# A change to a kernel

A Trainium2 kernel in Tile. Each change is traced through the code before it is run; then its result is given, and at the end why.

## The inputs

From the reference program:

~~~python
kernel_name = 'mk_gnn_preln_d1_gnn_r8_ca77dd'
_drawn_inputs = setup_inputs
def setup_inputs(seed: int=0):
    np.random.seed(seed)
    _w = jnp.asarray
    def _rec_inputs():
        import jax
        import jax.numpy as jnp
        _gk = jax.random.key(seed)
        x = -0.000202 + 1 * jax.random.normal(jax.random.fold_in(_gk, 1), (6250, 128), jnp.float32)
        src = jax.random.randint(jax.random.fold_in(_gk, 2), (200000,), 0, 6250, jnp.int32)
        dst = jnp.minimum((6250 * jax.random.uniform(jax.random.fold_in(_gk, 3), (200000,)) ** 2.0).astype(jnp.int32), 49999)
        _o = jnp.argsort(dst, stable=True)
        src = src[_o]
        dst = dst[_o]
        edge_attr_20 = jax.random.uniform(jax.random.fold_in(_gk, 11), (200000, 20), jnp.float32, 0.0, 1)
        edge_weight1 = jax.random.uniform(jax.random.fold_in(_gk, 13), (200000, 1), jnp.float32, 0.0, 1)
        return (x, src, dst, edge_attr_20, edge_weight1)
    x, src, dst, edge_attr_20, edge_weight1 = _rec_inputs()
    def _L0_gnn_setup():
        import jax, jax.numpy as jnp
        import numpy as np
        N_ATOMS = 6250
        N_PAIRS = 200000
        F = 128
        NF = 128
        RBF = 20
        LOG2 = float(np.log(2.0))
        def shifted_softplus(x):
            return jax.nn.softplus(x) - LOG2
        key = jax.random.key(seed)
        ks = jax.random.split(key, 12)
        inv = lambda n: 1.0 / np.sqrt(n)
        return {'atomic_embedding': jax.random.normal(ks[0], (N_ATOMS, F), jnp.float32), 'pair_indices': jax.random.randint(ks[1], (2, N_PAIRS), 0, N_ATOMS, jnp.int32), 'f_ij': jax.random.uniform(ks[2], (N_PAIRS, RBF), jnp.float32), 'f_ij_cutoff': jax.random.uniform(ks[3], (N_PAIRS, 1), jnp.float32), 'W_in': jax.random.normal(ks[4], (F, NF), jnp.float32) * inv(F), 'W_f1': jax.random.normal(ks[5], (RBF, NF), jnp.float32) * inv(RBF), 'b_f1': jnp.zeros((NF,), jnp.float32), 'W_f2': jax.random.normal(ks[6], (NF, NF), jnp.float32) * inv(NF), 'b_f2': jnp.zeros((NF,), jnp.float32), 'W_o1': jax.random.normal(ks[7], (NF, F), jnp.float32) * inv(NF), 'b_o1': jnp.zeros((F,), jnp.float32), 'W_o2': jax.random.normal(ks[8], (F, F), jnp.float32) * inv(F), 'b_o2': jnp.zeros((F,), jnp.float32)}
    _L0_gnn_all = _L0_gnn_setup()
    _L0_gnn_in = {k: v for k, v in _L0_gnn_all.items() if k in ('W_in', 'W_f1', 'b_f1', 'W_f2', 'b_f2', 'W_o1', 'b_o1', 'W_o2', 'b_o2')}
    del _L0_gnn_all
    return {'x': x, 'src': src, 'dst': dst, 'edge_attr_20': edge_attr_20, 'edge_weight1': edge_weight1, 'L0_gnn_W_in': _L0_gnn_in['W_in'], 'L0_gnn_W_f1': _L0_gnn_in['W_f1'], 'L0_gnn_b_f1': _L0_gnn_in['b_f1'], 'L0_gnn_W_f2': _L0_gnn_in['W_f2'], 'L0_gnn_b_f2': _L0_gnn_in['b_f2'], 'L0_gnn_W_o1': _L0_gnn_in['W_o1'], 'L0_gnn_b_o1': _L0_gnn_in['b_o1'], 'L0_gnn_W_o2': _L0_gnn_in['W_o2'], 'L0_gnn_b_o2': _L0_gnn_in['b_o2']}
def setup_inputs(seed=0):
    import zlib
    import numpy as np
    out = dict(_drawn_inputs(seed))
    spreads = {'L0_gnn_b_f1': (0.0, 0.1),
     'L0_gnn_b_f2': (0.0, 0.1),
     'L0_gnn_b_o1': (0.0, 0.1),
     'L0_gnn_b_o2': (0.0, 0.1)}
    factors = {}
    for name, (base, spread) in spreads.items():
        noise = np.random.default_rng([zlib.crc32(name.encode()), seed]).standard_normal(out[name].shape)
        drawn = base * np.exp(spread * noise) if base else spread * noise
        out[name] = jnp.asarray(drawn.astype(out[name].dtype))
    for name, factor in factors.items():
        out[name] = (out[name] * factor).astype(out[name].dtype)
    return out
~~~

## The kernel

This version passes the check below. Parts that the changes do not touch are left out, as marked.

~~~python
from contextlib import ExitStack
import concourse.bass as bass
import concourse.tile as tile
from concourse import mybir
from concourse._compat import with_exitstack
F32 = mybir.dt.float32
BF16 = mybir.dt.bfloat16
I32 = mybir.dt.int32
I16 = mybir.dt.int16
F16 = mybir.dt.float16
AF = mybir.ActivationFunctionType
ALU = mybir.AluOpType
AX = mybir.AxisListType
PSUM = bass.MemoryType.PSUM
DRAM = bass.MemoryType.DRAM
SP = mybir.EngineType.SP
EPS = 1e-5
P = 128
SC = 1024
SEG = 512
GRP = 16
CAP = 32
# ... lines 23 to 29 stand in the diff
RLAST = 2
RKQ = 8
ULAG = 7
AT = {
    "pm": (1, "D2"), "rem1": (2, "DM"), "rem2": (2, "DR"), "ext": (2, "AX"), "p0": (3, "PE2"), "p1": (3, "PE2"),
    "p2": (4, "PE1"), "p3": (4, "PE1"), "o0": (4, "A0"), "o1": (4, "A0"), "o2": (5, "L"), "o3": (5, "A0"), "rg0": (4, "A1"), "rg1": (5, "A1"),
    "over_pe": (1, "PE1"), "over_out": (1, "PE1"), "over_idx": (5, "DM"), "over_dg": (6, "L"), "over_row": (6, "PE2"),
    "over_eq": (1, "D0"), "over_sum": (8, "PE2"), "over_copy": (1, "A0"), "over_ji": (2, "DM"), "over_int": (3, "AX"),
    "so0": (-4, "D2"), "so1": (-2, "D2"), "so2": (-1, "DR"), "evac": (1, "DM"), "unit": (0, "PE2"), "rk_group": (-6, "DR"),
    "rk_local": (-2, "D2"), "rk_count": (-5, "PE2"), "rk_own": (-4, "D0"), "rk_over": (-2, "PE2"), "rk_slot": (-1, "D1"),
    "stat": (-1, "DR"), "rs0": (0, "AX"), "norm": (0, "D2"), "tp": (1, "PE2"), "relu": (2, "AE"), "mm": (2, "PE1"),
    "x1": (3, "L"), "rm": (3, "D0"), "x2": (3, "A2"), "x3": (4, "DR"), "fmax": (-4, "D2"), "f1": (0, "A1"),
    "f2": (0, "D2"), "f3": (1, "A2"), "f4": (1, "D2"), "l_eq": (1, "DM"), "l_count": (2, "PE2"), "l_dup": (1, "D0"),
    "l_scan": (1, "D1"), "l_before": (1, "PE2"), "l_index": (1, "D0"), "l_id": (2, "DR"), "l_place": (4, "PE2"),
    "l_take": (1, "D0"), "l_dg": (0, "AE"), "l_same": (1, "D0"), "l_sum": (1, "PE2"), "l_copy": (1, "L"),
    "l_ji": (1, "DM"), "l_int": (4, "L"),
}
UCLASS = 0
LSHIFT = 0
MAGIC = 12582912.0
BIG = 1024
SW = 16
LEARLY = 12
LLAG = 12
LASTLAG = 5
LCAP = 7
LZERO = (9, 11, 13, 41)
PW = 387
MW = 388
PREP_GAP = 9
TAIL_AHEAD = 5
WIN = 21
WSEG = 256
HB = 64
NR = 3 * WIN
NACC = 4
FPARTS = ((0, 3), (3, 2), (5, 1))
CQ = 16
EARLY_N = 256
ZMAX = 60.0
@with_exitstack
def tile_gnn(ctx: ExitStack, tc: tile.TileContext, x, fB, cT, srcT, srcr, srci, dstr, win_, wf1, wf2, bias, bo1c, wo1,
             wo2, consts, ident, cmap, out, n_edges):
    nc = tc.nc
    N = out.shape[0]
    NP = x.shape[0]
    NB, RB, BE = fB.shape
    EP = NB * BE
    KF = 6 * RB
    K1 = KF + 3
    FE = RB * BE // P
    NSC = EP // SC
    HALF = NSC // 2
    spread = big(NSC)
    NCH = -(-n_edges // P)
    NQ = -(-NCH // 4)
    NPT = NP // P
    groups = node_groups(NP)
    tgroups = [(g * 512, min(4, (NP - g * 512) // P)) for g in range(-(-NP // 512))]
    NG = len(groups)
    caps = base_caps(NP, NSC)
    ACC_R = NP + P
    GN = NP // GRP
    ZR = 10 if ACC_R % 10 == 0 else 1
    ZEARLY = 3
    K1_END, K2_END, K3_END = 0, 12, 100
    Z2, Z3 = [0, 1, 1, 2, 2, 3, 3, 3, 3, 3], range(14, 44, 3)
    mpq = sorted_quads(NQ)
    mpi = {q: n for n, q in enumerate(mpq)}
    rounds = unit_rounds(mpq)
    uslots = unit_slots(rounds)
    units = {i for us in uslots for i in us}
    mbufs = [max(len(qs) + sum(q > qs[-1] and q + 4 <= us[2 * j + 1] for q in mpq) for qs, us in zip(rounds, uslots))
             for j in range(2)]
    splain = [q for q in range(NQ) if q not in mpi]
    plain = {q: n for n, q in enumerate(splain)}
    NS = len(splain)
    SR = -(-NS // 2)
    LB, LE = listed(NS) if spread else (0, 0)
    CE = min(128, EP // P) if spread else EP // P
# ... lines 110 to 131 left out
    wk = edge.enter_context(tc.tile_pool(name="wk", bufs=2))
    sp_ = edge.enter_context(tc.tile_pool(name="sp", bufs=4))
    ps = edge.enter_context(tc.tile_pool(name="ps", bufs=2, space=PSUM))
# ... lines 135 to 163 left out
    iotw = cp.tile([P, GN // 2 + SLOTS], F16, name="iot")
    iot = iotw[:, GN // 2:]
# ... lines 166 to 244 left out
        hps = ps.tile([P, 4, P], F32, tag="B", name="hps", bufs=4)
# ... lines 246 to 255 left out
        xps = ps.tile([P, 4, P], F32, tag="B", name="xps", bufs=4)
# ... lines 257 to 384 left out
        t = ps.tile([P, 512], F32, tag="B", name="lcnt", bufs=4)
# ... lines 386 to 407 left out
        t = ps.tile([P, 512], F32, tag="B", name="lpre", bufs=4)
# ... lines 409 to 419 left out
        nc.vector.tensor_scalar(bad, row, float(P), None, op0=ALU.is_gt)
# ... lines 421 to 443 left out
        t = ps.tile([P, 512], F32, tag="B", name="lid", bufs=4)
# ... lines 445 to 457 left out
    def l_start(j):
        mp["L", j] = {"so": idl[:, j:j + 1]}
# ... lines 460 to 468 left out
        t = ps.tile([P, 512], F32, tag="B", name="lsum", bufs=4)
# ... lines 470 to 522 left out
            pp = ps.tile([P, 2, 256], F32, tag="B", name="pp", bufs=4)
# ... lines 524 to 573 left out
    def rank_group(r):
        qs = mpq[RKQ * r:RKQ * r + RKQ]
        nc4 = 4 * len(qs)
        srcf = wk.tile([P, 4 * RKQ], F32, tag="srcf", name="srcf", bufs=1)
        o = 4 * (NS + RKQ * r)
        nc.vector.tensor_scalar(srcf[:, :nc4], srcT_sb[:, o:o + nc4], float(GN // 2), None, op0=ALU.subtract)
        srcf = srcf[:, :nc4]
        cnt = wk.tile([P, 4 * RKQ], F32, tag="cnt", name="cnt", bufs=1)[:, :nc4]
        nc.vector.tensor_scalar(cnt, srcf, 1.0 / GN, 0.5 / GN, op0=ALU.mult, op1=ALU.add)
# ... lines 583 to 587 left out
        rk[r] = {"G": G[:, :nc4], "n": nc4, "qs": qs, "srcf": srcf, "cnt": cnt}
    def rank_local(r):
        nc4 = rk[r]["n"]
        ext = exts[r % 2]
        nc.vector.scalar_tensor_tensor(ext[:, :nc4, 1], rk[r]["cnt"], float(-GN), rk[r]["srcf"], op0=ALU.mult,
# ... lines 593 to 612 left out
        t = ps.tile([P, 512], F32, tag="B", name="rkp", bufs=4)
# ... lines 614 to 618 left out
        nc.vector.tensor_reduce(rank, rk[r]["ps"][:, :n * GRP].rearrange("p (x g) -> p x g", g=GRP), axis=AX.X,
                                op=ALU.max)
# ... lines 621 to 624 left out
        t = ps.tile([P, 512], F32, tag="B", name="rko", bufs=4)
# ... lines 626 to 657 left out
        pt = mp[q]["pt"]
        a = pt[:, :, (k - 1) * P:k * P]
        nc.vector.tensor_tensor(pt[:, :, k * P:(k + 1) * P], a, high(a), op=ALU.subtract)
        if k == 2:
            del st[q]
    def part_ext(q):
        r, j = divmod(mpi[q], RKQ)
        nc.scalar.copy(mp[q]["pt"][:, :, 3 * P:MW], rk[r]["ext"][:, 4 * j:4 * j + 4])
    def permute(q, k):
        h, s = divmod(k, 2)
        t = ps.tile([P, 512], F32, tag="B", name="pq", bufs=4)
        for c in (2 * h, 2 * h + 1):
            nc.tensor.matmul(t[:, :MW], mp[q]["pm"][:, c, s * P:(s + 1) * P], high(mp[q]["pt"][:, c:c + 1, :MW])[:, 0],
                             start=(c == 2 * h), stop=(c == 2 * h + 1))
        mp[q]["q", k] = t
    def perm_out(q, k):
        h, s = divmod(k, 2)
        if s == 0:
            mp[q]["sg", h] = wk.tile([P, 2, MW], BF16, tag="eq", name="sg", bufs=3)
        nc.scalar.copy(mp[q]["sg", h][:, s], mp[q].pop(("q", k))[:, :MW])
    def regroup(q, h):
        sg = mp[q].pop(("sg", h))
        for j in range(2):
            if h == 0:
                mp[q]["ms", j] = wk.tile([P, 2, MW], BF16, tag=f"ms{j}", name="mst", bufs=mbufs[j])
            nc.sync.dma_start(mp[q]["ms", j][h::2].rearrange("p s f -> p (s f)"),
                              sg[j * HB:(j + 1) * HB].rearrange("p s f -> p (s f)"))
    def over_pe(q):
        qs = mpq[mpi[q] // 2 * 2:mpi[q] + 1]
        t = ps.tile([P, 512], F32, tag="B", name="po", bufs=4)
        for p in qs:
            for c in range(4):
                nc.tensor.matmul(t[:, :PW], mp[p]["pm"][:, c, GRP * BCAP:], high(mp[p]["pt"][:, c:c + 1, :PW])[:, 0],
                                 start=(p == qs[0] and c == 0), stop=(p == q and c == 3))
        mp[q]["po"] = t
    def over_out(q):
        nc.scalar.copy(mos[mpi[q] // 2 % 2][:, :PW], mp[q].pop("po")[:, :PW])
    def over_idx(q):
        mo = mos[mpi[q] // 2 % 2]
        so = sp_.tile([P, 1], F32, tag="ovs", name="ovs", bufs=5)
        nc.vector.scalar_tensor_tensor(so, mo[:, PW - 1:PW], float(GN), mo[:, PW - 2:PW - 1], op0=ALU.mult, op1=ALU.add)
        mp[q]["so"] = so
    def over_dg(q):
        jd = sp_.tile([P, 2], F32, tag="ojd", name="ojd", bufs=5)
        nc.scalar.activation(jd[:, 0:1], mp[q]["so"], AF.Identity, bias=off)
        mp[q]["jd"] = jd
    def over_row(q):
        t = ps.tile([P, 512], F32, tag="B", name="orow", bufs=4)
        if q in mpi:
            mo = mos[mpi[q] // 2 % 2]
            for k in range(2):
                nc.tensor.matmul(t[:, :P], mo[:, PW - 2 + k:PW - 1 + k].to_broadcast([P, P]), unit2[:, k],
                                 start=(k == 0), stop=(k == 1))
        else:
            nc.tensor.matmul(t[:, :P], onesf, mp[q]["dg"], start=True, stop=True)
        mp[q]["row"] = t
    def over_eq(q):
        eq = wk.tile([P, P], BF16, tag="oeq", name="oeq", bufs=1)
        nc.vector.tensor_scalar(eq, mp[q].pop("row")[:, :P], mp[q]["so"], None, op0=ALU.is_equal)
        mp[q]["eq"] = eq
    def over_sum(q):
        t = ps.tile([P, 512], F32, tag="B", name="osum", bufs=4)
        mo = mos[mpi[q] // 2 % 2]
        nc.tensor.matmul(t[:, :P + 4], mp[q]["eq"], mo[:, 2 * P:], start=True, stop=False)
        nc.tensor.matmul(t[:, :P], mp[q]["eq"], mo[:, P:2 * P], start=False, stop=False)
        nc.tensor.matmul(t[:, :P], mp[q]["eq"], mo[:, :P], start=False, stop=True)
        mp[q]["sum"] = t
    def over_copy(q):
        s = sp_.tile([P, 132], F32, tag="os", name="os", bufs=6)
        nc.scalar.copy(s[:, :P + 4], mp[q].pop("sum")[:, :P + 4])
        mp[q]["os"] = s
    def over_ji(q):
        s, jd = mp[q]["os"], mp[q]["jd"]
        nc.vector.scalar_tensor_tensor(jd[:, 1:2], s[:, P + 3:P + 4], wgt2, jd[:, 0:1], op0=ALU.is_lt, op1=ALU.mult)
    def over_int(q):
        ji = sp_.tile([P, 1], I32, tag="oji", name="oji", bufs=5)
        nc.scalar.activation(ji, mp[q]["jd"][:, 1:2], AF.Identity, bias=trash)
        mp[q]["ji"] = ji
    def over_scatter(q):
        scatter(mp[q]["os"][:, :P], mp[q]["ji"][:, 0:1])
    def unit_oh(r, s, h):
        qs = rounds[r]
        for q in qs[h * len(qs) // 3:(h + 1) * len(qs) // 3]:
            so = wk.tile([P, GN], BF16, tag="so", name="so", bufs=RND + 1)
            w = mp[q]["ms", s // 2][:, s % 2].bitcast(F32)
            nc.vector.tensor_scalar(so, iotw[:, :GN], w[:, 3 * P // 2:3 * P // 2 + 1], None, op0=ALU.is_equal)
            mp[q]["oh"] = so
    un = {}
    def unit_pe(r, s):
        ts = []
        for g in range(4):
            t = ps.tile([P, 512], F32, tag="B", name="un", bufs=4)
            ts.append(t)
        qs = rounds[r]
        for q in qs:
            for k in range(3):
                for g in range(4):
                    v = slice(g * CAP, (g + 1) * CAP)
                    nc.tensor.matmul(ts[g][:, :GN], mp[q]["ms", s // 2][v, s % 2, k * P:(k + 1) * P], mp[q]["oh"][v],
                                     start=(q == qs[0] and k == 0), stop=(q == qs[-1] and k == 2))
        un[r, s] = ts
    def unit_evac(r, s):
        for g, t in enumerate(un.pop((r, s))):
            o = (8 * (s % 2) + 4 * (s // 2) + g) * GN
            v = accT[:, o:o + GN]
            if r == 0:
                nc.vector.tensor_copy(v, t[:, :GN])
            else:
                nc.vector.tensor_tensor(v, t[:, :GN], v, op=ALU.add)
    def s3_scatter(q):
        if q in mpi:
            return
        if plainq(q):
            for c in range(nchunks(q)):
                scatter(st[q]["s"][:, c, :P], st[q]["ji"][:, c:c + 1])
        else:
            w, k = divmod(plain[q] - LB, SW)
            for c in range(nchunks(q)):
                scatter(st[q]["m"][:, c, :P], lst["ji", w][:, 4 * k + c:4 * k + c + 1], l_base(w) + P)
        del st[q]
    idx = {}
    late = {}
    def load_idx(s, lo, hi, tag, **kw):
        dst_sb = pg.tile([HALF, hi - lo], I32, tag=tag, name="dst_sb", **kw)
        nc.sync.dma_start(dst_sb, dstr[s * HALF:(s + 1) * HALF, lo:hi])
        idx[s, lo] = dst_sb
    def c_load(b):
        n = min(4 * CQ, EP // P - 4 * CQ * b)
        t_ = ld.tile([P, 4 * CQ], F32, tag="cb", name="cb", bufs=2)
        nc.sync.dma_start(t_[:, :n], cT[:, 4 * CQ * b:4 * CQ * b + n])
        late["c", b] = t_
    def src_cols(a, b):
        t_ = wk.tile([P, b - a], I32, tag="lm", name="srci", bufs=2)
        nc.sync.dma_start(t_, srcT[:, a:b])
        late["srci", a] = t_
    def src_narrow(a, b, eng):
        eng.tensor_copy(srcT_sb[:, a:b], late["srci", a])
    def src_rows(tag, cast_tag):
        src_i = pg.tile([SR, SC], I32, tag=tag, name="src_i")
        nc.sync.dma_start(src_i, srci[:SR, :])
        late["src_i"] = src_i, cast_tag
    def src_cast(eng):
        src_i, tag = late.pop("src_i")
        s16 = pg.tile([SR, SC], I16, tag=tag, name="s16")
        eng.tensor_copy(s16, src_i)
        nc.sync.dma_start(src16[:SR, :], s16)
    with tc.manual_schedule():
        nc.scalar.preload_act_table_set("natural_log_exp_and_others")
        nc.gpsimd.memset(zero, 0.0)
        nc.gpsimd.iota(iotw, pattern=[[1, GN // 2 + SLOTS]], base=-(GN // 2), channel_multiplier=0, allow_small_or_imprecise_dtypes=True)
        fts = []
        for i in range(2):
            ft_ = cp.tile([P, 2 * SC], BF16, name=f"ft{i}")
            fts.append(ft_)
            nc.gpsimd.memset(ft_[96:P, :], 1.0)
        for j in range(ZEARLY):
            zero_piece(nc.gpsimd, 0, j)
        xt_load(0)
        nc.scalar.dma_start(con, consts)
        fb_load(0)
        nc.scalar.dma_start(idt, ident)
        load_idx(0, 0, SC, "pm")
        src_rows("pm", "pt")
        nc.scalar.dma_start(win_sb, win_)
        nc.scalar.dma_start(w1f, wf1)
        for a, b in ((0, CE), (4 * NS, CB)) if CB > CE else ((0, CE),):
            src_cols(a, b)
# ... lines 825 to 898 left out
        def consts_late():
# ... lines 900 to 907 left out
            nc.vector.tensor_scalar(unit2[:, 1], iot[:, :P], lane, float(GN), op0=ALU.is_equal, op1=ALU.mult)
# ... lines 909 to 913 left out
            nc.vector.tensor_scalar(iotl, iotw[:, GN // 2:GN // 2 + P + LCAP], float(LCAP - 1), None, op0=ALU.subtract)
# ... lines 915 to 1001 left out
            bps = ps.tile([P, 4, P], F32, tag="B", name="bps", bufs=4)
# ... lines 1003 to 1011 left out
            late["wabs"] = t_, v_
        def bound_sum():
            t_ = ps.tile([P, 512], F32, tag="B", name="gps", bufs=4)
            nc.tensor.matmul(t_[:, :P], late["wabs"][1], late["wabs"][0], start=True, stop=True)
            late["gps"] = t_
        def bound_max():
            nc.vector.tensor_reduce(zcol[:, 0:1], late["gps"][:, :P], axis=AX.X, op=ALU.max)
        def large_own():
            nc.vector.tensor_reduce(zcol[:, 1:2], fmax, axis=AX.X, op=ALU.max)
            nc.vector.scalar_tensor_tensor(zcol[:, 1:2], zcol[:, 1:2], 1.0, zcol[:, 0:1], op0=ALU.max, op1=ALU.mult)
            nc.vector.tensor_scalar(zcol[:, 2:3], zcol[:, 1:2], ZMAX, None, op0=ALU.is_gt)
        def large_any():
            t_ = ps.tile([P, 512], F32, tag="B", name="lps", bufs=4)
            nc.tensor.matmul(t_[:, 0:1], onesf, zcol[:, 2:3], start=True, stop=True)
            late["lps"] = t_
        def large_all():
            nc.vector.tensor_scalar(zcol[:, 3:4], late["lps"][:, 0:1], 0.0, None, op0=ALU.is_gt)
        def r0_load(g):
            o, T = tgroups[g]
            t_ = ld.tile([P, 4, P], F32, tag="fb", name="r0t", bufs=2)
            nc.sync.dma_start(wide(t_[:, :T], T), rows(accs[0], o, T))
            pst["r", g] = t_
        def r0_tp(g):
            T = tgroups[g][1]
            tp = ps.tile([P, 4, P], F32, tag="B", name="rtp", bufs=4)
            for t in range(T):
                nc.tensor.transpose(tp[:, t, :], pst["r", g][:, t, :], idt)
            pst["p", g] = tp
        def r0_add(g):
            o, T = tgroups[g]
            v = nodes(accT, o, T)
            nc.vector.tensor_tensor(v, tiles(pst["p", g], T), v, op=ALU.add)
        def x_load(k):
            tag, n = (("pt", 3), ("pt", 3), ("pm", 2), ("pm", 2))[k]
            t_ = pg.tile([P, MW, 4] if tag == "pt" else [P, 4, 2 * P], F32, tag=tag, name="xl")
            v = t_.rearrange("p a b -> p (a b)")
            g0 = sum((3, 3, 2, 2)[:k])
            for g in range(g0, min(g0 + n, len(tgroups))):
                o, T = tgroups[g]
                xl[g] = v[:, (g - g0) * 512:(g - g0 + 1) * 512].rearrange("p (t f) -> p t f", f=P)
                nc.sync.dma_start(wide(xl[g][:, :T], T), rows(x, o, T))
        def x_last(g):
            o, T = tgroups[g]
            xl[g] = fts[(g - 10) // 2].bitcast(F32)[:, (g - 10) % 2 * 4 * P:((g - 10) % 2 + 1) * 4 * P].rearrange("p (t f) -> p t f", f=P)
            nc.sync.dma_start(wide(xl[g][:, :T], T), rows(x, o, T))
        def x_bias(g):
            T = tgroups[g][1]
            v = xl[g][:, :T]
            nc.vector.tensor_tensor(v, v, bo2b.unsqueeze(1).to_broadcast([P, T, P]), op=ALU.add)
        if spread:
            k = clear(mid + 9, busy, 2)
            at(k - 1, "D2", bound_abs)
            at(k, "PE2", bound_sum)
            at(k + 1, "D0", bound_max)
            k = clear(NQ - 1, busy, 2)
            at(k - 1, "D2", large_own)
            at(k, "PE2", large_any)
            at(k + 1, "D0", large_all)
        else:
            for fn in (bound_abs, bound_sum, bound_max):
                at(0, "D0", fn)
            for fn in (large_own, large_any, large_all):
                at(NQ + 1, "D0", fn)
        at(mid, "L", late_loads)
        at(mid + 6 if spread else 0, "PE2", late_bias)
        at(mid + 7 if spread else 0, "D0", late_add)
        xl = {}
        for k in range(4):
            at(mpq[-1] + 7 + k, "L", x_load, k)
        for g in range(10, len(tgroups)):
            at(max(NQ + 1, mpq[-1] + 11), "L", x_last, g)
        for g in range(len(tgroups)):
            at(mpq[-1] + (10 if g < 10 else 7) + g, "D2", x_bias, g)
        r0_at = 0
        for g in range(len(tgroups)):
            i = clear(max(r0_at + 1, ret_at + 5), units)
            r0_at = i
            at(i - 2, "L", r0_load, g)
            at(i, "PE2", r0_tp, g)
            at(i + 1, "D0", r0_add, g)
# ... lines 1092 to 1098 stand in the diff
            k = max(k + 1, i + AT["rk_own"][0])
            at(k, AT["rk_own"][1], rank_own, r)
            k = clear(max(k, i + AT["rk_over"][0]), units)
            at(k, AT["rk_over"][1], rank_over, r)
            k = max(k + 1, i + AT["rk_slot"][0])
            assert k <= i + 1
            at(k, AT["rk_slot"][1], rank_slot, r)
        for k in range(1, -(-NS // 2)):
            if not LB <= 2 * k < LE:
                at(max(0, splain[2 * k] - 4), "L", sb_load, k)
        for w in range(NW):
            for g in range(wsize[w] // 4):
                n = LB + SW * (w - 1) + 4 * g - LSHIFT
                i = splain[n] + 2 if w else 6 + 2 * g
                while w and (i not in mpi or i in units):
                    i -= 1
                for k in range(2):
                    kk = (LB + SW * w + 4 * g) // 2 + k
                    at(max(0, i + k - 2), "L", sb_load, kk)
                    put("l_eq", i + k, l_eq, kk)
                i = put("l_count", i, l_count, (LB + SW * w) // 4 + g, busy=units)
                k = put("l_dup", i, l_dup, w, g)
            i = put("l_scan", i, l_scan, w)
            i = put("l_before", i - 1, l_before, w, busy=units)
            put("l_index", i, l_index, w)
            assert i + 1 <= splain[LB + SW * w] + 1
            put("l_id", i, l_id, w)
            i = put("l_place", i, l_place, w, busy=units)
            put("l_take", i, l_take, w)
            i = clear(wend[w] + wlag[w], units)
            at(i, "L", l_start, w)
            put("l_dg", i, l_dg, w)
            at(i, "PE2", over_row, ("L", w))
            put("l_same", i, l_same, w)
            k = clear(i + AT["l_sum"][0], units)
            at(k - 1, "L", l_load, w)
            at(k, AT["l_sum"][1], l_sum, w)
            put("l_copy", k, l_copy, w)
            put("l_ji", k, l_ji, w)
            k = put("l_int", k, over_int, ("L", w))
            at(k, "S", over_scatter, ("L", w))
        if LE:
            for k in range(NACC):
                at(LZERO[k], "L", zero_list, k)
        for q in mpq:
            put("pm", q, perm_oh, q)
            put("rem1", q, part_rem, q, 1)
            put("rem2", q, part_rem, q, 2)
            put("ext", q, part_ext, q)
            if q + 4 in units:
                for s in range(4):
                    at(q + 3, "PE2", permute, q, s)
                for s in range(4):
                    at(q + 3, "PE2", perm_out, q, s)
                for h in range(2):
                    at(q + 4, "L", regroup, q, h)
            else:
                for s in range(4):
                    put(f"p{s}", q, permute, q, s)
                    put(f"o{s}", q, perm_out, q, s)
                for h in range(2):
                    put(f"rg{h}", q, regroup, q, h)
            if mpi[q] % 2 or q == mpq[-1]:
                k = mpq[mpi[q] + 1] if mpi[q] + 1 < len(mpq) else q + 3
                put("over_pe", k, over_pe, q)
                put("over_out", k, over_out, q)
                put("over_idx", q, over_idx, q)
                put("over_dg", q, over_dg, q)
                k = put("over_row", q, over_row, q, busy=units)
                put("over_eq", k, over_eq, q)
                k = put("over_sum", q, over_sum, q, busy=units)
                put("over_copy", k, over_copy, q)
                put("over_ji", k, over_ji, q)
                k = put("over_int", k, over_int, q)
                at(k, "S", over_scatter, q)
        last = mpq[-1]
        for r, us in enumerate(uslots):
            for s, k in enumerate(us):
                for h in range(3):
                    d, point = AT[f"so{h}"]
# ... lines 1179 to 1206 left out
        for i in range(max(NQ + 7, last + 22, r0_end + 2, lend + 24)):
# ... lines 1208 to 1342 left out
            pp = ps.tile([P, 132], F32, tag="B", name="fpp", bufs=4)
# ... lines 1344 to 1385 left out
            w = tgroups[g][1] * P
            z = pt.tile([P, 512], F32, tag="z", name="tz", bufs=4)
            nc.tensor.matmul(z[:, :w], wo1_sb, tl[g]["oT"][:, :w], start=True, stop=True)
            tl[g]["z"] = z
        def t_ln(g):
            w = tgroups[g][1] * P
            z = tl[g]["z"]
            e = tk.tile([P, 512], F32, tag="e", name="te")
            nc.scalar.activation(e[:, :w], z[:, :w], AF.Abs, bias=bo1_sb)
            nc.scalar.activation(e[:, :w], e[:, :w], AF.Exp, scale=-1.0)
            l = tk.tile([P, 512], F32, tag="l", name="tl")
            nc.scalar.activation(l[:, :w], e[:, :w], AF.Ln, bias=half, scale=0.5)
            tl[g]["l"] = l
        def t_act(g):
            w = tgroups[g][1] * P
            a = tk.tile([P, 512], F32, tag="a", name="ta")
            nc.vector.scalar_tensor_tensor(a[:, :w], tl[g]["z"][:, :w], nbo1, tl[g]["l"][:, :w], op0=ALU.max,
                                           op1=ALU.add)
            tl[g]["act"] = a
        def t_y(g):
            y = pt.tile([P, 4, P], F32, tag="y", name="ty")
            for t in range(tgroups[g][1]):
                nc.tensor.matmul(y[:, t, :], tl[g]["act"][:, t * P:(t + 1) * P], wo2_sb, start=True, stop=True)
            tl[g]["y"] = y
        def t_out(g):
            o, T = tgroups[g]
            w = T * P
            y = tk.tile([P, 4, P], F32, tag="yo", name="yo")
            nc.vector.tensor_tensor(y[:, :T], tl[g]["y"][:, :T], xl[g][:, :T], op=ALU.add)
            if N - o >= w:
                nc.sync.dma_start(rows(out, o, T), wide(y[:, :T], T))
            else:
                n = min(T, 2)
                for h in range(T // n):
                    b = o + h * n * P
                    full, rest = divmod(min(max(N - b, 0), n * P), n)
                    if full:
                        nc.sync.dma_start(out[b:b + full * n, :].rearrange("(p t) f -> p t f", t=n),
                                          y[:full, h * n:(h + 1) * n])
                    if rest:
                        nc.sync.dma_start(out[b + full * n:b + full * n + rest, :].rearrange("(p t) f -> p t f", p=1),
                                          y[full:full + 1, h * n:h * n + rest])
            del tl[g]
        for g in range(min(TAIL_AHEAD, TG)):
            for k in (1, 2, 3):
                t_load(g, k)
        for j in range(-1, TG + 4):
            if TAIL_AHEAD <= j + TAIL_AHEAD < TG:
                for k in (1, 2, 3):
                    t_load(j + TAIL_AHEAD, k)
            if j + 1 < TG:
                t_sum1(j + 1)
                t_sum2(j + 1)
            if 0 <= j < TG:
                t_tp(j)
            if 0 <= j - 1 < TG:
                t_cp(j - 1)
                t_z(j - 1)
            if 0 <= j - 3 < TG:
                t_act(j - 3)
                t_y(j - 3)
            if 0 <= j - 1 < TG:
                t_ln(j - 1)
            if 0 <= j - 4 < TG:
                t_out(j - 4)
def sorted_quads(nq):
    qs, q = [], MP0
    while q < nq - MPEND:
        qs.append(q)
        q += MPGAPS[(len(qs) - 1) % len(MPGAPS)]
    return qs
def unit_rounds(qs):
    n = max(1, (len(qs) + RND - 1 - RLAST) // RND)
    return [qs[RND * r:RND * (r + 1)] for r in range(n - 1)] + [qs[RND * (n - 1):]]
UCLASSES = (lambda i, g: i in g and i - 3 not in g, lambda i, g: i in g, lambda i, g: i not in g,
            lambda i, g: True, lambda i, g: i not in g and i - 3 not in g)
def unit_slots(rounds):
    end = rounds[-1][-1]
    grouped = {q for qs in rounds for q in qs}
    out, used = [], set()
# ... lines 1466 to 1472 stand in the diff
            while i in used or (not last and i <= end and not UCLASSES[UCLASS](i, grouped)):
                i += 1
            used.add(i)
            us.append(i)
        out.append(us)
    return out
def listed(ns):
    return LEARLY, ns // 4 * 4
def unit_its(qs):
    return {i for us in unit_slots(unit_rounds(qs)) for i in us}
def clear(i, busy, n=1):
    while any(i + k in busy for k in range(n)):
        i += 1
    return i
def node_groups(n):
    first = min(EARLY_N, n)
    return [(0, first // P)] + [(o, min(2, (n - o) // P)) for o in range(first, n, 256)]
def big(n_sc):
    return n_sc >= 64
def prep_start(g):
    busy = unit_its(sorted_quads(4 * PREP_GAP * (g + 8)))
    return clear(7 + PREP_GAP * (g - 1), busy, 2) - 1
def base_caps(n, n_sc):
    groups = node_groups(n)
    caps = []
    for s in range(n_sc):
        ready = n
        if big(n_sc) or s < 2:
            for g in range(1, len(groups)):
                if prep_start(g) + 3 >= 2 * s - 4:
                    ready = groups[g][0]
                    break
        caps.append(ready - WIN)
    return caps
def _layout(inputs):
    import numpy as np
    p = "L0_gnn_"
    x = np.asarray(inputs["x"])
    src, dst = np.asarray(inputs["src"]), np.asarray(inputs["dst"])
    f, c = np.asarray(inputs["edge_attr_20"]), np.asarray(inputs["edge_weight1"])
    n, e = x.shape[0], src.shape[0]
    rb = f.shape[1]
    be = 4 * SC
    np_ = -(-n // P) * P
    ep = -(-e // be) * be
    pad = ep - e
    xp = np.pad(x, ((0, np_ - n), (0, 0)))
    fp = np.pad(f, ((0, pad), (0, 0)))
    srcp = np.concatenate([src, (np.arange(pad) * (n // P) % n).astype(src.dtype)])
    dstp = np.pad(dst, (0, pad), mode="edge")
    n_sc = ep // SC
    caps = np.array(base_caps(np_, n_sc), np.float32)
    lane = np.arange(P)
    con = np.zeros((P, 16), np.float32)
    con[:, 0] = lane % HB // 3
    con[:, 1] = np.power(3.0, 63.0 - lane)
    con[:, 2] = 2.0 * con[:, 1]
    con[:, 3] = np_ + lane
    con[:, 4] = 0.5
    con[:, 13] = lane
    con[:, 14] = np_ // GRP // 2 - con[:, 3]
    con[:6 * rb, 15] = 1.0 / 6
    con[6 * rb:6 * rb + 3, 15] = 1.0 / 3
    nch = -(-e // P)
    nq = -(-nch // 4)
    mq = sorted_quads(nq)
    order = [q for q in range(nq) if q not in mq] + mq + list(range(nq, ep // P // 4))
    cols = np.array([4 * q + c for q in order for c in range(4)])
    cmap = np.empty(ep // P, np.int32)
    cmap[cols] = np.arange(ep // P)
    con[:n_sc // 2, 5] = caps[:n_sc // 2]
    con[:n_sc // 2, 6] = caps[n_sc // 2:]
    part = np.array([0, 0, 0, 1, 1, 2])
    for r in range(6 * rb + 3):
        con[r, 7 + (part[r // rb] if r < 6 * rb else r - 6 * rb)] = 1.0
    for r in range(3):
        con[r, 10 + r] = con[HB + r, 10 + r] = 1.0
    idt = np.eye(P).astype(np.float32)
    wf1, bf1 = np.asarray(inputs[p + "W_f1"]), np.asarray(inputs[p + "b_f1"])
    return {
# ... lines 1553 to 1586 left out
~~~

## The check

Each version is built for the chip and then run in the instruction-level simulator with its race detector on. The run must end, and the outputs must be finite and agree with the reference within bounds. A version can fail by a data race, a semaphore race, a deadlock, NaN or inf, wrong values, a read of memory that it has not written, or a refusal by the build. The simulator fills memory that was never written with NaN and refuses most reads of bytes that still belong to an earlier tile. Tile gives a tile its slot at its first write; tiles of one tag take their slots in the order in which the code first writes them, while other ready work may be reordered; a deadlock over slots is found when the kernel is built.

## Change 1, to the kernel above

~~~diff
--- before.py
+++ after.py
@@ -23,7 +23,7 @@
 BCAP = 16
 OVC = 128
 SLOTS = GRP * BCAP + OVC
-MP0 = 4
+MP0 = 2
 MPGAPS = (2,)
 MPEND = 1
 RND = 8
@@ -1092,7 +1092,7 @@
         for r in range(-(-len(mpq) // RKQ)):
             i = mpq[RKQ * r]
             early = i < 8
-            i = max(i, 6)
+            i = max(i, 4)
             put("rk_group", i, rank_group, r)
             put("rk_local", i, rank_local, r)
             k = put("rk_count", i, rank_count, r, busy=units)
@@ -1466,7 +1466,7 @@
     for r, qs in enumerate(rounds):
         a = qs[-1] + ULAG
         last = r == len(rounds) - 1
-        step = 2 if last else (rounds[r + 1][-1] - qs[-1]) / 4
+        step = 2 if last else min(RND // 2, (rounds[r + 1][-1] - qs[-1]) / 4)
         us = []
         for s in range(4):
             i = a + int(s * step)
~~~

### Trace

1. Hunks.
- `MP0` 4 to 2: `mpq` starts earlier and grows; touches `NS`, `rounds`, `uslots`, `mbufs`, `LE`, `cmap`, `caps`, tags pm, pt, ms0/ms1, so, B.
- `max(i, 6)` to `max(i, 4)`: ranking of group 0 moves two ticks earlier; reads `srcT_sb`, writes `exts`, PSUM tag B.
- `step` capped at `RND // 2` = 4: unit slots of non-last rounds; tags so (`bufs=RND + 1`) and B.

2. Sizes. EP = 49·4096 = 200704, NSC = 196, `spread` true, NCH = 1563, NQ = 391. Before: mpq = 4..388, 193 quads, NS = 198. After: 2..388, 194 quads, NS = 197. SR = 99 in both; LE = 196 in both. splain becomes 0, 1, 3, 5, ..., 389, 390. `_layout` calls the same `sorted_quads`, so `cmap` and `o = 4 * (NS + RKQ * r)` agree.

3. Rounds. n = (194+8−1−2)//8 = 24, as before (198//8 = 24). The last round is mpq[184:] = 370..388, 10 quads; before it was 372..388, 9 quads. Is the length a problem?

4. Hunk 3. Ordinary rounds: 16/4 = 4, unchanged by the cap. Round 22 ends at 368: uncapped 20/4 = 5, capped 4. a = 375; candidates 375, 379, 383, 387. UCLASS 0 needs `i in g and i - 3 not in g`: 376, 380, 384, 388. The last round has a = 395: 395, 397, 399, 401. Round 0: a = 23, slots 24, 28, 32, 36. No slots coincide. `mbufs` is recomputed from these: the last round needs 10; round 0, j=1 needs 8 plus q in 18..32 = 16. The ms tags follow the schedule.

5. Tag so. `unit_oh` allocates `wk.tile([P, GN], BF16, tag="so", name="so", bufs=RND + 1)`, 9 slots, one tile per q. For the last round, h = 0, 1, 2 cover qs[0:3], qs[3:6], qs[6:10]: ten tiles for each s. Before, the nine-quad round filled exactly 9 slots, which matches the constant.

6. Placement. `so0` is (−4, D2), `so1` (−2, D2), `so2` (−1, DR), `unit` (0, PE2). The loop prints `d, point = AT[f"so{h}"]`; the `at` calls are in left-out lines 1179 to 1206. By the table, for slot 395 the tiles are written at 391, 393 and 394, and `unit_pe` runs at 395. All ten writes are thus traced before the readers, under `tc.manual_schedule()`.

7. Can the tenth write find a slot? It needs the first tile (q = 370) released, meaning its 12 matmuls in `unit_pe` finish. The loop is `for q in qs` outermost, so q = 370's matmuls come first on TensorE and need only `oh` of 370, `ms`, and four B tiles. The tenth write then stalls VectorE until TensorE reaches tick 395's `unit_pe`. A cycle forms if anything TensorE needs before that lies behind the tenth write on VectorE. The Trainium skill, page "PSUM — Partial Sum Buffer", states that the VectorE queue is strict FIFO and matmuls run in program order.

8. What lies behind it? `unit_pe` first-writes four tiles of tag B with `bufs=4`, so every earlier B tile must be released for `g` = 3 of q = 370. Last overflow pair: mpi[388] = 193, odd; k = 391; `over_pe` at 392, `over_out` at 392 (ScalarE). `over_row` at 394 (PE2), a B tile. Its reader `over_eq` is at 395, point D0, on VectorE, after `so2` at 394 DR. So: tenth `so` write waits for q = 370's g = 3 matmul; that waits for the `orow` slot; `orow` is released by `over_eq`; `over_eq` sits behind the tenth write. If `put` shifts `over_row` past 395, this link drops; `put` is left out, but 394 is not in `units`. `r0_add` and TensorE PE1 work at 395 may add links. The cycle closes. Before the change the ninth write had a free slot and `over_eq` proceeded.

9. Later slots repeat the excess: for 397, `so0` at 393 writes three more tiles while six of slot 395 are live, and also rebinds `mp[q]["oh"]`. That overlap suggests the left-out lines treat the last round's placement differently, so step 6's ticks are uncertain. Ten tiles against nine slots stand regardless.

10. Hunk 2. i = max(2, 4) = 4: `rk_group` at −2, `rk_local` 2, `rk_count` −1, against 0, 4, 1 before. Negative ticks depend on `put`. The assertion `k <= i + 1` keeps the same relative form, with units starting at 24. `rank_group` reads `srcT_sb` columns from 788; the load uses `(4 * NS, CB)`, consistent, with the narrowing left out. `part_ext` for q = 2 at tick 4 needs `rk_local` no later; relative to MP0 the shift equals the old one.

11. Weighing. The tag-so overflow is certain from printed counts; under fixed engine order it yields a slot cycle found at build. Early-tick problems from hunk 2 are only possible. If the last round interleaves writes and matmuls, the version could pass. The forecast is a deadlock.

Verdict before the run: it deadlocks (chance of passing: 27 in 100).

### Result

The version deadlocked.

~~~text
DeadlockException: Deadlock detected!
Tile un_39723 (needed by I-39727, InstMatmult from kernel.py::756) is waiting for a slot of tag 'B' of pool 'ps' (bufs=4); all of that tag's slots are held by orow_39692, orow_39694, un_39721, un_39722.
Tile so_39690 (needed by I-39691, InstTensorScalarPtr from kernel.py::743) is waiting for a slot of tag 'so' (without tag= or offset=, a tile's tag is its name) of pool 'wk' (bufs=9); all of that tag's slots are held by so_39599, so_39601, so_39603, so_39671, so_39673, so_39675, so_39684, so_39686, so_39688.
If the tiles on a line above must be live at the same time, raise bufs= for their tag or give some of them another tag.
  line 1583, in kernel: with tile.TileContext(nc) as tc:
~~~

## Trying a fix

Steps 5 to 8 hold: nine `so` tiles fill `bufs=9`, `so_39690` is the tenth, and `un_39723` waits for B behind `orow_39692` and `orow_39694`. `unit_rounds` permits a last round of `RND + RLAST` quads, so the tag needs that count, not `RND + 1`.

~~~diff
--- before.py
+++ after.py
@@ -739,5 +739,5 @@
         qs = rounds[r]
         for q in qs[h * len(qs) // 3:(h + 1) * len(qs) // 3]:
-            so = wk.tile([P, GN], BF16, tag="so", name="so", bufs=RND + 1)
+            so = wk.tile([P, GN], BF16, tag="so", name="so", bufs=RND + RLAST)
             w = mp[q]["ms", s // 2][:, s % 2].bitcast(F32)
             nc.vector.tensor_scalar(so, iotw[:, :GN], w[:, 3 * P // 2:3 * P // 2 + 1], None, op0=ALU.is_equal)
~~~

All ten masks of a last-round slot fit, so VectorE gets past the tenth write to the reads that free the `orow` tiles, and `unit_pe` obtains its fourth B tile. The extra slot is 392 BF16 elements, 784 bytes per partition padded to 800, and the SBUF total is not printed. The earlier ranking of hunk 2 or a tail collision could still hide a second fault. The one-for-one match of slots to quads is what the nine-quad round had. Chance of passing: 72 in 100.

The patched version passed the check.

The run confirms that ten `so` slots let the build finish and the check pass; the patched version was not run on a chip. The patch cures the fault and adds no order. It gives up one slot of 800 bytes per partition and no part of the change. That VectorE reads behind the write free both `orow` tiles is likely, since part of that order is left out. No run tested hunk 2 or hunk 3 alone.

## Why change 1 failed

The deciding rule comes from the message: a tile waits until a slot of its tag is released. Under `tc.manual_schedule()` VectorE keeps the order in which the code writes its instructions, so reads queued behind a stalled write cannot free their tiles. Before the change the last round had nine quads, one for each slot, and no write of that round had to wait for its own `unit_pe`.

On a chip. The build stops while the instructions are being ordered, so no program exists and nothing reaches a chip.

The trace in hindsight. Steps 3, 5 and 8 decided it.

Step 8, "waits for q = 370's g = 3 matmul; that waits for the `orow` slot": two `orow` tiles hold slots, so the stall comes at the third tile, un_39723, likely g = 2. One of them is likely from the `("L", w)` call of `over_row`, which the step does not count.

Step 9, "writes three more tiles while six of slot 395 are live": the ids in the message fall in runs of 3, 3 and 4, likely one slot's ten, and the patched version passes with 10 slots, so this overlap is likely false as traced.

Steps 6, 8, 9 and 10 rested on left-out lines (`put`, the `so` placement). The patched version keeps hunk 2's early ticks, so step 10's doubt is closed for this check.

To carry over. When a schedule constant changes the length of a list that is cut into rounds, recount the remainder round and compare it with the `bufs` of each tag that holds one tile per member until a common reader runs. If it exceeds the slots, check whether that reader needs a slot released by work queued behind the stalled write.
